# A change to a kernel

A Trainium2 kernel in raw Bass. Each change is traced through the code before it is run; then its result is given, and at the end why.

## The inputs

From the reference program:

~~~python
kernel_name = 'mk_vit_tower_d1_tok_img256_r4_9300f0'
~~~

The reference program's inputs, by name, type and shape:

~~~text
x: float32 [4, 1, 1024, 64]
L0_tok_d_gamma_batched: float32 [1024, 1024]
L0_tok_Wq: float32 [64, 64]
L0_tok_bq: float32 [64]
L0_tok_Wk: float32 [64, 64]
L0_tok_bk: float32 [64]
L0_tok_Wv: float32 [64, 64]
L0_tok_bv: float32 [64]
L0_tok_Wo: float32 [64, 64]
L0_tok_bo: float32 [64]
L0_tok_prelu_a: float32 []
L0_attn_Wx: float32 [64, 128]
L0_attn_bx: float32 [128]
L0_attn_Wbc: float32 [64, 256]
L0_attn_bbc: float32 [256]
L0_attn_Wd: float32 [64, 128]
L0_attn_bd: float32 [128]
L0_attn_Wy: float32 [128, 64]
L0_attn_by: float32 [64]
L0_ffn_gate_w: float32 [64, 16]
L0_ffn_gate_b: float32 [16]
L0_ffn_w1: float32 [16, 64, 128]
L0_ffn_w2: float32 [16, 64, 128]
L0_ffn_w3: float32 [16, 128, 64]
~~~

## The kernel

This version passes the check below. Parts that the changes do not touch are left out, as marked.

~~~python
from contextlib import ExitStack
import concourse.bass as bass
from concourse import mybir
F32 = mybir.dt.float32
BF16 = mybir.dt.bfloat16
I32 = mybir.dt.int32
ALU = mybir.AluOpType
ACT = mybir.ActivationFunctionType
AX_X = mybir.AxisListType.X
PE_ENGINE = mybir.EngineType.PE
SP_ENGINE = mybir.EngineType.SP
P = 128
NB, T, D = 4, 1024, 64
CH = 128
NE, HID = 16, 128
HALVES, UNITS = 2, 4
LAST = UNITS - 1
BH = NB // HALVES
CW = T // 2
JT = T // P
UT = BH * CW // P
TT = UT // BH
STEPS = JT
ALL_STEPS = UNITS * STEPS
DENSE_UNIT = 3
ROUTED_UNITS = (0, 1, 2)
PARTS = len(ROUTED_UNITS)
GB = 4
PAIRS = GB // 2
OWN = NE
OWN_GROUPS = OWN // GB
SHARED = 2 * UT
GROUPS = (OWN + SHARED) // GB
ROUTED = PARTS * GROUPS
def part_of(u):
    return ROUTED_UNITS.index(u)
def part_and_group(n):
    return divmod(n, GROUPS)
SHARED_NO = {n: i for i, n in enumerate(n for n in range(ROUTED) if part_and_group(n)[1] >= OWN_GROUPS)}
SHARED_AT = {i: n for n, i in SHARED_NO.items()}
DENSE = 2 * NE
ALL_GROUPS = ROUTED + DENSE
ALL_PAIRS = ALL_GROUPS // 2
EPS = 1e-5
LAST_TILES = 4
COMBINES = UT // LAST_TILES
D0, X0, B0, C0, SSMCOLS = 0, 128, 256, 384, 512
BK, BQ, BX, BB, BC, BD, PRELU, BO, BY, NVEC = 0, 1, 2, 3, 4, 5, 6, 7, 8, 9
NEG_A, NEG_BO, HALF_BD, NDER = 0, 1, 2, 3
VW, VB, VO, VCOLS = 0, 128, 256, 320
CG = P + 2 * NE
BEAT = {
    "relu": (1, 1), "sq1": (2, 2), "std1": (2, 4), "tanh_table": (6, 4), "turned": (4, 5), "tanh": (14, 6),
    "keep": (15, 11), "half": (21, 21, 27), "sqrt_table": (14, 15), "sq2": (18, 18), "std2": (18, 18, 19), "h": (20, 21),
    "center1": (2, 2), "turn": (5, 6), "d": (7, 7), "x": (8, 8), "b": (10, 12), "c": (12, 14), "out": (15, 16),
    "center2": (16, 17), "turn_h": (20, 19, 19), "count": (24, 21, 25), "owner_row": (27, 14, 35), "prelu": (0, 0),
    "var1": (0, 2), "scale1": (5, 4), "xs": (9, 10), "bx": (11, 12), "scan0": (12, 14), "scan1": (12, 15),
    "read": (13, 15), "residual": (14, 15), "var2": (17, 18, 18), "scale2": (18, 18, 19), "rows2": (18, 1), "rows2_late": (20, 1, 28),
    "logits": (19, 18, 21), "mark0": (19, 19, 21), "one0": (22, 19, 21), "mark1": (22, 20, 22), "one1": (22, 21, 22), "place": (25, 24, 27),
    "slots": (25, 24, 32), "spread": (25, 27, 33), "owners": (30, 35, 35), "weights": (24, 22, 30), "dispatch": (4, 22),
}
ROUTING = ("count", "owner_row", "place", "slots", "spread", "owners")
DENSE_WORK = ("dispatch",)
MIX_LAG = 1
MIX_BUFS = 3
PV_LAG = 3
UB = 2 * STEPS
BEATS = UNITS * UB - 2 + PV_LAG + max(at[1] for at in BEAT.values()) + 1
FIRST_PROJ_BEAT = 2
PROJ1_BEATS = {5: "V", 7: "K0", 8: "Q0", 9: "K1", 10: "Q1"}
GATE_W_BEAT = 12
SLOT_BUFS = 3
ACT_BUFS = 4
WEIGHTS_AFTER = (-2, -2, -2, -2, 3, 3, 3, 6, 7, 7, 8, 8)
GIVEN_AFTER = 10
SPREAD_AFTER = {11: (0, 1, 2, 3, 4, 5, 6, 7)}
WEIGHS = {9: 3, 10: 3, 11: 3, 12: 2, 13: 2, 14: 2, 15: 1}
X_PAIR = 4
GIVEN_PAIRS = (5, 6)
FFN_BEAT = 62
FFN_RATES = (4, 0, 0, 1, 3, 0, 0, 1, 2, 0, 2, 0, 1, 0, 0, 0, 1, 1, 2, 0, 1, 1, 4, 0, 3, 0, 1)
POOL_ORDER = ("s0", "s1", "s2", "g0", "g1", "g2")
PIECES = 4
WEIGHT_BUFS = 8
RES_BUFS = 4
GIVEN_LOADS = 8
LEAD = 2
DENSE_RUNS = (0, 0, 0, 32)
FIRST_TURN = 18
def items():
    order, e = [], 0
    for r, n in enumerate(DENSE_RUNS):
        order += [("dense", k) for k in range(e, e + n)]
        e += n
        if r < PARTS:
            order += [("routed", g) for g in range(r * GROUPS, (r + 1) * GROUPS)]
    return order
ITEMS = items()
ROUTED_POS = [ITEMS.index(("routed", g)) for g in range(ROUTED)]
DENSE_POS = [ITEMS.index(("dense", k)) for k in range(DENSE)]
COMBINE_AFTER = (16, 17, 18, 21, 24, 26)
WARM = 30
def unit_end(u):
    return UB * (u + 1) - 2 + PV_LAG
def beat_of(name, u):
    at = BEAT[name]
    return at[1] if u == LAST else at[2] if u == LAST - 1 and len(at) > 2 else at[0]
def whole_squares(which, u):
    return u == LAST or (which == 1 and u == LAST - 1)
def due(name, m):
    units = ROUTED_UNITS if name in ROUTING else (DENSE_UNIT,) if name in DENSE_WORK else range(UNITS)
    return [u for u in units if m - unit_end(u) == beat_of(name, u)]
def scores_at(m):
    step = m // 2 if m % 4 == 2 else (m + 1) // 2
    return [step] if m % 4 in (2, 3) and 0 < step < ALL_STEPS else []
def pv_at(m):
    step = 2 * (m // 4 - 1) + m % 4
    return [step] if m % 4 < 2 and 0 <= step < ALL_STEPS else []
def piece_at(n):
    return n // PIECES - LEAD, n % PIECES
def expert_pieces_at(m):
    k = m - FFN_BEAT
    if not 0 <= k < len(FFN_RATES):
        return []
    first = sum(FFN_RATES[:k])
    return [piece_at(i) for i in range(first, first + FFN_RATES[k])]
def routed_pair(i):
    kind, g = ITEMS[2 * i] if 0 <= i < ALL_PAIRS else ("", 0)
    return g // 2 if kind == "routed" else None
END_AT = tuple(DENSE_POS[(c + 1) * NE - 1] // 2 + 1 for c in range(2))
TURN_AT = (max(END_AT[0] + 1, FIRST_TURN), END_AT[1])
ADD_AT = (TURN_AT[0] + 1, TURN_AT[1])
EARLY_PIECES = sum(len(expert_pieces_at(m)) for m in range(BEATS))
def out_order():
    order = []
    routed = [(u, m) for u in ROUTED_UNITS for m in range(COMBINES)]
    for n in range(ALL_PAIRS + 2):
        order += [part for part, at in zip(routed, COMBINE_AFTER) if at == n]
        if n in ADD_AT:
            order.append((DENSE_UNIT, ADD_AT.index(n)))
    return order
OUT_ORDER = out_order()
def build_layer(nc, xT, dgT, wqk, vecs, wssm, wgate, rows, wvo, wy, w12, w3, out):
    with ExitStack() as ctx:
        def sb(name, shape, dt=F32):
            return ctx.enter_context(nc.sbuf_tensor(name, shape, dt))
        def sem(name):
            return ctx.enter_context(nc.semaphore(name))
        slots_dram = [nc.dram_tensor(f"slots{r}", [GROUPS * GB * P, D], F32).ap() for r in range(PARTS)]
        given_dram = nc.dram_tensor("given", [BH, NE, CW], F32).ap()
        results_dram = [nc.dram_tensor(f"results{r}", [GROUPS * GB * P, D], F32).ap() for r in range(PARTS)]
        xs = sb("xs", [P, HALVES, T])
        kq = sb("kq", [P, HALVES, 2, T])
        dg = sb("dg", [P, 2, JT, CW])
        v = sb("v", [P, HALVES, JT, BH, D])
        mixed = sb("mixed", [P, MIX_BUFS, BH, CW])
        hT = sb("hT", [P, 2, CW])
        squares = sb("squares", [P, UT, D])
        n1 = sb("n1", [P, UT, D])
        n2 = sb("n2", [P, 2, TT, CG])
        nT = sb("nT", [P, CW])
        relu_neg = nT
        stats = sb("stats", [P, 2, 3, UT])
        tnh = sb("tnh", [P, BH, CW])
        keep = sb("keep", [P, BH, CW])
        drive = sb("drive", [P, BH, CW])
        read = tnh
        state = sb("state", [P, BH, 2, CW])
        h = sb("h", [P, UNITS, UT, D])
        wqk_sb = sb("wqk_sb", [P, 2 * P])
        wssm_sb = sb("wssm_sb", [P, SSMCOLS])
        wgate_sb = sb("wgate_sb", [P, 2 * NE])
        cg = sb("cg", [P, CG])
        center_m, gate_w = cg[:, 0:P], cg[:, P:CG]
        wv = sb("wv", [P, P])
        wy_sb = sb("wy_sb", [P, D])
        vec = sb("vec", [P, NVEC])
        der = sb("der", [P, NDER])
        row = sb("row", [P, NE])
        row_v = sb("row_v", [P, D])
        w12_sb = sb("w12_sb", [P, NE, 2 * HID])
        w12_shared = sb("w12_shared", [P, WEIGHT_BUFS, PAIRS, 2 * HID])
        w3_sb = sb("w3_sb", [P, NE * D])
        wvo_sb = mixed[0:D, 1, 1, 0:VCOLS]
        eps = sb("eps", [P, 1])
        ones_f = sb("ones_f", [P, 1])
        spare = sb("spare", [P, 4 * UNITS])
        ident = sb("ident", [P, P])
        before = sb("before", [P, P], BF16)
        ones = sb("ones", [P, P], BF16)
        rank_of = sb("rank_of", [P, NE])
        ones16 = sb("ones16", [P, NE])
        block_at = sb("block_at", [SHARED, NE])
        iota_i = sb("iota_i", [P, NE], I32)
        zeros = sb("zeros", [P, 256])
        logits = sb("logits", [P, UT, NE])
        best = sb("best", [P, 2, UT])
        top = sb("top", [P, 2, UT, NE])
        mark = sb("mark", [P, UT, NE])
        found = sb("found", [P, 2, UT, NE])
        slot = sb("slot", [P, UT, NE])
        r_b = sb("r_b", [P, 2, UT])
        chosen = sb("chosen", [P, UT + 1, NE], BF16)
        n_int = sb("n_int", [P, NE], I32)
        first_slot = sb("first_slot", [P, NE])
        slot_f = sb("slot_f", [P, 2, UT])
        slot_i = sb("slot_i", [P, PARTS, 2, UT], I32)
        is_past = sb("is_past", [SHARED, NE])
        owner_col = sb("owner_col", [SHARED, 1])
        owner_i = sb("owner_i", [1, PARTS * SHARED], I32)
        diff = sb("diff", [P, UNITS, UT])
        half_tanh = sb("half_tanh", [P, UNITS, UT])
        weight = sb("weight", [P, UNITS, UT, 2])
        slots = sb("slots", [P, SLOT_BUFS, 2 * GB, D])
        slots_t = sb("slots_t", [P, 2, 2 * PAIRS, P])
        silu = sb("silu", [P, 2, 2, PAIRS * P])
        act = sb("act", [P, ACT_BUFS, 2, PAIRS * P])
        res = xs[:, :, :].rearrange("p h (n d) -> p h n d", d=D).rearrange("p h (c n) d -> p (h c) n d", c=RES_BUFS // HALVES)
        back_v = sb("back_v", [P, PARTS, UT, 2, D])
        nT2 = sb("nT2", [P, CW])
        dispatch = sb("dispatch", [P, 2, UT, NE])
        given_t = mixed[0:NE, 0]
        sum_t = sb("sum_t", [P, 2, CW // 2])
        weighed = dg[:, :, :, :].rearrange("p a j t -> p (a j) t")
        ring = ctx.enter_context(nc.psum_tensor("ring", [P, 4, CW], F32))
        acc = ctx.enter_context(nc.psum_tensor("acc", [P, CW], F32))
        side = ctx.enter_context(nc.psum_tensor("side", [P, 2, CW], F32))
        turn = ctx.enter_context(nc.psum_tensor("turn", [P, CW], F32))
        ld_wqk, ld_vec, ld_wvo, ld_small, ld_w3 = (sem(f"ld_{n}") for n in ("wqk", "vec", "wvo", "small", "w3"))
        ld_w12 = sem("ld_w12")
        ld_shared = [sem(f"ld_shared{i}") for i in range(WEIGHT_BUFS)]
        ld_x = [[sem(f"ld_x{hh}{c}") for c in range(2)] for hh in range(HALVES)]
        ld_dg = [sem(f"ld_dg{i}") for i in range(8)]
        zeroed = sem("zeroed")
        consts_pool, consts, der_done = sem("consts_pool"), sem("consts"), sem("der_done")
        wvo_done, wv_done = sem("wvo_done"), sem("wv_done")
        cg_done, gate_w_done = sem("cg_done"), sem("gate_w_done")
        kq_proj, kq_done, v_proj, v_done = sem("kq_proj"), sem("kq_done"), sem("v_proj"), sem("v_done")
        scores_done, mixed_done, pv_done = sem("scores_done"), sem("mixed_done"), sem("pv_done")
        relu_done, prelu_done = sem("relu_done"), sem("prelu_done")
        cen_done = [sem("cen1"), sem("cen2")]
        squared = [sem("squared1"), sem("squared2")]
        var_done = [sem("var1"), sem("var2")]
        std_done = [sem("std1"), sem("std2")]
        norm_done = [sem("norm1"), sem("norm2")]
        turned, nT_done = sem("turned"), sem("nT_done")
        d_done, x_done, b_done, c_done = sem("d_done"), sem("x_done"), sem("b_done"), sem("c_done")
        tanh_done, sig_done, keep_done = sem("tanh_done"), sem("sig_done"), sem("keep_done")
        xs_done, bx_done, scan_done, read_done = sem("xs_done"), sem("bx_done"), sem("scan_done"), sem("read_done")
        wy_done, hT2_done = sem("wy_done"), sem("hT2_done")
        logits_done = sem("logits_done")
        h2_done, h_done = sem("h2_done"), sem("h_done")
        chosen_done, count_done, count_read = sem("chosen_done"), sem("count_done"), sem("count_read")
        slot_done, owner_done = sem("slot_done"), sem("owner_done")
        spread_done, owner_row = sem("spread_done"), sem("owner_row")
        diff_done, half_done = sem("diff_done"), sem("half_done")
        raw_taken, scale_done = sem("raw_taken"), sem("scale_done")
        scattered = [sem(f"scattered{i}") for i in range(PARTS)]
        ld_slots = [sem(f"ld_slots{i}") for i in range(SLOT_BUFS)]
        sturned, sin_done = sem("sturned"), sem("sin_done")
# ... lines 261 to 272 left out
        def unit_of(u):
            return u // 2, u % 2
        def load_of_dg(th, j):
            return ld_dg[4 * th + j // 2]
        def rows_b(b):
            return slice(b * D, (b + 1) * D)
        def slots_bank(i):
            return ring[:, 0, :] if i == 0 else acc[:, :]
# ... lines 281 to 283 left out
        def given_bank(b):
            return side[0:NE, 1 - b, :]
        def turned_sum(c):
            return side[:, 1, 0:GB * D]
        def cg_tiles():
            return side[:, :, 0:2 * CG].rearrange("p k (t c) -> p k t c", c=CG)
        def count_bank(u):
            return turn[:, 0:(UT + 1) * NE]
        def owner_bank(u):
            return turn[0:1, CW - SHARED:CW]
        def own_expert(block):
            return NE - 1 - block
        def hidden_banks(n):
            return ring[:, 2 * (n % 2):2 * (n % 2) + 2, :]
        def tiles(bank):
            return bank.rearrange("p (i d) -> p i d", d=D)
        def rows2(u):
            return n2[:, u % 2, :, 0:P]
        def row2(u, i):
            return n2[:, u % 2, i // BH, i % BH * D:(i % BH + 1) * D]
        def raw_logits(u):
            return n2[:, u % 2, :, P:CG].rearrange("p t (b e) -> p t b e", b=BH)
        KQ_ORDER = ("K0", "Q0", "K1", "Q1")
        def kq_bank(hh, name):
            if hh == 0:
                return side[:, 0 if name[0] == "K" else 1, :]
            return {"K0": turn[:, :], "Q0": side[:, 0, :], "K1": side[:, 1, :], "Q1": turn[:, :]}[name]
        def v_bank(hh, c):
            return (turn[:, :], acc[:, :])[c] if hh == 0 else side[:, c, :]
        def kq_part(hh, name):
            c = int(name[1])
            return kq[:, hh, 0 if name[0] == "K" else 1, c * CW:(c + 1) * CW]
        @block.sync
        def _(sp):
            def load_x(hh, c):
                sp.dma_start(xs[:, hh, c * CW:(c + 1) * CW],
                             xT[hh * BH:(hh + 1) * BH, :, c * CW:(c + 1) * CW].rearrange("b d t -> (b d) t")
                             ).then_inc(ld_x[hh][c], 16)
            def load_dg(th, jj):
                sp.dma_start(dg[:, th, 2 * jj:2 * jj + 2, :],
                             dgT[2 * jj * P:(2 * jj + 2) * P, th * CW:(th + 1) * CW]
                             .rearrange("(a p) t -> p a t", p=P)).then_inc(ld_dg[4 * th + jj], 16)
# ... lines 326 to 346 left out
            def store_given():
                sp.wait_ge(given_done, BH)
                for b in range(BH):
                    sp.dma_start(given_dram[b], given_t[:, b, :]).then_inc(given_stored, 16)
            def spread_given(i):
                sp.wait_ge(given_stored, 16 * BH)
                sp.wait_ge(mixed_done, ALL_STEPS)
                e = slice(i * NE // GIVEN_LOADS, (i + 1) * NE // GIVEN_LOADS)
                for b in range(BH):
                    sp.dma_start(weighed[rows_b(b), e, :],
                                 given_dram[b, e, :].unsqueeze(0).broadcast_to([D, NE // GIVEN_LOADS, CW])).then_inc(ld_given[i], 16)
            def load_slots(i):
                r, g = part_and_group(2 * i)
                if g == 0:
                    sp.wait_ge(scattered[r], 16 * 2 * UT)
                if i >= SLOT_BUFS:
                    sp.wait_ge(sturned, i - SLOT_BUFS + 1)
                sp.dma_start(slots[:, i % SLOT_BUFS, :, :],
                             slots_dram[r][g * GB * P:(g + 2) * GB * P, :]
                             .rearrange("(n p) c -> p n c", p=P)).then_inc(ld_slots[i % SLOT_BUFS], 16)
            def load_weights(k):
                r, g = part_and_group(SHARED_AT[k])
                if g == OWN_GROUPS:
                    sp.wait_ge(owner_done, r + 1)
                _, owner = nc.values_load_multi_w_load_instructions(
                    owner_i[0:1, k * GB:(k + 1) * GB], engines=[SP_ENGINE], min_val=0, max_val=NE - 1,
                    skip_runtime_bounds_check_because="the owner of a block is at most NE - 1")
                if k >= WEIGHT_BUFS:
                    sp.wait_ge(hid_done, ROUTED_POS[SHARED_AT[k - WEIGHT_BUFS]] + 1)
                for j in range(GB):
                    sp.dma_start(w12_shared[rows_b(j % 2), k % WEIGHT_BUFS, j // 2, :],
                                 w12[bass.ds(owner[j] * D, D), :]).then_inc(ld_shared[k % WEIGHT_BUFS], 16)
# ... lines 379 to 390 left out
            def out_tiles(u, i0, n_tiles, b):
                hh, c = unit_of(u)
                t0, nt = c * TT + i0 // BH, n_tiles // BH
                sp.dma_start(
                    out[hh * BH + b, t0 * P:(t0 + nt) * P, :].rearrange("(t p) d -> p t d", p=P),
                    h[:, u, i0:i0 + n_tiles, :].rearrange("p (t b) d -> p t b d", b=BH)[:, :, b, :]).then_inc(out_done, 16)
# ... lines 397 to 409 left out
            def link(ins):
                n[0] += 1
                ins.then_inc(consts_pool, 1)
                pool.wait_ge(consts_pool, n[0])
# ... lines 414 to 434 left out
            def scatter(u):
                r = part_of(u)
                pool.wait_ge(zeroed, 16 * PARTS)
                pool.wait_ge(norm_done[1], u + 1)
                pool.wait_ge(slot_done, r + 1)
                for i in range(UT):
                    if i == UT // 2:
                        pool.wait_ge(scattered[r], 16 * UT)
                    for k in range(2):
                        pool.indirect_dma_start(
                            out=slots_dram[r], out_offset=bass.IndirectOffsetOnAxis(ap=slot_i[:, r, k, i:i + 1], axis=0),
                            in_=row2(u, i), in_offset=None).then_inc(scattered[r], 16)
            def gather(u):
                r = part_of(u)
                for i in range(RES_BUFS):
                    pool.wait_ge(stored[i], 16 * ((r + 1) * GROUPS // 2 // RES_BUFS))
                for i in range(UT):
                    if i == UT - 2:
                        pool.wait_ge(gathered[r * COMBINES], 16 * UT)
                    for k in range(2):
                        pool.indirect_dma_start(
                            out=back_v[:, r, i, k, :], out_offset=None, in_=results_dram[r],
                            in_offset=bass.IndirectOffsetOnAxis(ap=slot_i[:, r, k, i:i + 1], axis=0)
                        ).then_inc(gathered[r * COMBINES + i // LAST_TILES], 16)
# ... lines 459 to 466 left out
            def take_kq(hh, name):
                n = 4 * hh + KQ_ORDER.index(name)
                s.wait_ge(kq_proj, n + 1)
                col = BK if name[0] == "K" else BQ
                s.activation(kq_part(hh, name), kq_bank(hh, name), ACT.Identity, bias=vec[:, col:col + 1]).then_inc(kq_done, 1)
            def relus(u):
                s.wait_ge(pv_done, (u + 1) * STEPS)
                if u >= 1:
                    s.wait_ge(c_done, u)
                if u >= 2:
                    s.wait_ge(h2_done, u - 1)
                s.activation(hT[:, u % 2, :], acc[:, :], ACT.Relu, bias=vec[:, BO:BO + 1]).then_inc(relu_done, 1)
                s.activation(relu_neg[:, :], acc[:, :], ACT.Relu, scale=-1.0, bias=der[:, NEG_BO:NEG_BO + 1]).then_inc(relu_done, 1)
# ... lines 480 to 495 left out
            def take_raw(u):
                s.wait_ge(cen_done[1], u + 1)
                if u >= 2:
                    s.wait_ge(scattered[part_of(u - 2)], 16 * 2 * UT)
                s.activation(n2[:, u % 2].rearrange("p (k t) c -> p k t c", k=2), cg_tiles(), ACT.Copy).then_inc(raw_taken, 1)
            def norm_std(which, u):
                s.wait_ge(var_done[which], u + 1)
                s.activation(stats[:, which, 1, :], stats[:, which, 0, :], ACT.Sqrt, scale=1.0 / D,
                             bias=eps[:, 0:1]).then_inc(std_done[which], 1)
            def scale_rows(u):
                s.wait_ge(scale_done, u + 1)
                s.wait_ge(raw_taken, u + 1)
                for i in range(UT):
                    last = s.activation(row2(u, i), row2(u, i), ACT.Copy, scale=stats[:, 1, 2, i:i + 1])
                last.then_inc(norm_done[1], 1)
            def load_table(u, n, func):
                s.activation(spare[:, 4 * u + n:4 * u + n + 1], eps[:, :], func)
            def take_turned(u):
                s.wait_ge(turned, u + 1)
                s.activation(nT[:, :], turn[:, :], ACT.Copy).then_inc(nT_done, 1)
            def take_d(u):
                s.wait_ge(d_done, u + 1)
                if u >= 1:
                    s.wait_ge(wy_done, u)
                    s.wait_ge(scan_done, 2 * u)
                s.activation(tnh[:, :, :], side[:, :, :], ACT.Tanh, scale=0.5, bias=der[:, HALF_BD:HALF_BD + 1]).then_inc(tanh_done, 1)
                s.wait_ge(tanh_done, u + 1)
                s.activation(drive[:, :, :], tnh[:, :, :], ACT.Copy, scale=0.5, bias=0.5).then_inc(sig_done, 1)
            def take_keep(u):
                s.activation(keep[:, :, :], tnh[:, :, :], ACT.Copy, scale=-0.5, bias=0.5).then_inc(keep_done, 1)
            def take_h(u):
                s.wait_ge(h2_done, u + 1)
                s.activation(h[:, u].rearrange("p i d -> p (i d)"), side[:, 1, :], ACT.Copy).then_inc(h_done, 1)
            def take_x(u):
                s.wait_ge(x_turned, 1)
                s.activation(nT2[:, :], x_bank, ACT.Copy).then_inc(nT2_done, 1)
            def take_given(b):
                s.wait_ge(given_turned, b + 1)
                s.activation(given_t[:, b, :], given_bank(b), ACT.Copy).then_inc(given_done, 1)
            def take_sum(c):
                s.wait_ge(res_done, DENSE_POS[(c + 1) * NE - 1] + 1)
                s.activation(sum_t[:, c, :], sum_bank, ACT.Copy).then_inc(sum_done, 1)
            def half_tanhs(u):
                s.wait_ge(diff_done, u + 1)
                s.activation(half_tanh[:, u], diff[:, u], ACT.Tanh, scale=0.5).then_inc(half_done, 1)
            def take_slots(i):
                s.wait_ge(sturned, i + 1)
                if i >= 2:
                    s.wait_ge(hid_done, ROUTED_POS[2 * (i - 2) + 1] + 1)
                s.activation(slots_t[:, i % 2].rearrange("p n c -> p (n c)"), slots_bank(i), ACT.Copy).then_inc(sin_done, 1)
            def silus(n):
                s.wait_ge(hid_done, n + 1)
                if n >= 2:
                    s.wait_ge(act_done, n - 1)
                s.activation(silu[:, n % 2], hidden_banks(n)[:, :, 0:PAIRS * P], ACT.Silu).then_inc(silu_done, 1)
            def take_result(i):
                s.wait_ge(res_done, ROUTED_POS[2 * i + 1] + 1)
                if i >= RES_BUFS:
                    s.wait_ge(stored[i % RES_BUFS], 16 * (i // RES_BUFS))
                s.activation(res[:, i % RES_BUFS].rearrange("p n d -> p (n d)"), result_bank, ACT.Copy).then_inc(res_read, 1)
                r, g = part_and_group(2 * i)
                s.wait_ge(res_read, i + 1)
                s.dma_start(results_dram[r][g * GB * P:(g + 2) * GB * P, :]
                            .rearrange("(n p) d -> p n d", p=P), res[:, i % RES_BUFS]).then_inc(stored[i % RES_BUFS], 16)
# ... lines 560 to 624 left out
        def _(pe):
            def warm_up(n):
                for i in range(n):
                    pe.matmul(ring[:, 0, 0:P], ones[:, :], ones[:, :], start=True, stop=True)
# ... lines 629 to 644 left out
            def project_v(hh, c):
                pe.wait_ge(wv_done, 2 if c == 0 else 3)
                if hh == 1:
                    pe.wait_ge(kq_done, 4)
                pe.wait_ge(ld_x[hh][c], 16)
                for j in range(JT // 2):
                    x0 = c * CW + j * P
                    mm = pe.matmul(v_bank(hh, c)[:, j * P:(j + 1) * P], xs[:, hh, x0:x0 + P], wv[:, :], start=True, stop=True)
                mm.then_inc(v_proj, 1)
# ... lines 654 to 696 left out
            def turn_norm(u):
                pe.wait_ge(norm_done[0], u + 1)
                rows_ = n1[:, :, :].rearrange("p (t b) d -> p t (b d)", b=BH)
                for t in range(TT):
                    mm = pe.transpose(turn[:, t * P:(t + 1) * P], rows_[:, t, :], ident[:, :])
                mm.then_inc(turned, 1)
            def product(col, done):
                for b in range(BH):
                    mm = pe.matmul(side[:, b, :], wssm_sb[rows_b(b), col:col + CH], nT[rows_b(b), :], start=True, stop=True)
                mm.then_inc(done, 1)
            def product_d(u):
                pe.wait_ge(nT_done, u + 1)
                if u == 0:
                    pe.wait_ge(ld_small, 64)
                    pe.wait_ge(kq_done, 8)
                    pe.wait_ge(gate_w_done, 1)
                else:
                    pe.wait_ge(h_done, u)
                product(D0, d_done)
            def product_x(u):
                pe.wait_ge(tanh_done, u + 1)
                product(X0, x_done)
            def product_b(u):
                pe.wait_ge(xs_done, u + 1)
                product(B0, b_done)
            def product_c(u):
                pe.wait_ge(bx_done, u + 1)
                product(C0, c_done)
            def ssm_out(u):
                pe.wait_ge(read_done, u + 1)
                for b in range(BH):
                    mm = pe.matmul(side[rows_b(b), 0, :], wy_sb[:, :], read[:, b, :], start=True, stop=True)
                mm.then_inc(wy_done, 1)
            def center2(u):
                pe.wait_ge(hT2_done, u + 1)
                for t in range(TT):
                    mm = pe.matmul(side[:, t // 2, t % 2 * CG:(t % 2 + 1) * CG], hT[:, u % 2, t * P:(t + 1) * P], cg[:, :],
                                   start=True, stop=True)
                mm.then_inc(cen_done[1], 1)
            def turn_h(u):
                pe.wait_ge(raw_taken, u + 1)
                for t in range(TT):
                    mm = pe.transpose(side[:, 1, t * P:(t + 1) * P], hT[:, u % 2, t * P:(t + 1) * P], ident[:, :])
                mm.then_inc(h2_done, 1)
            def count(u):
                r = part_of(u)
                pe.wait_ge(chosen_done, r + 1)
# ... lines 744 to 756 left out
            def owner_rows(u):
                r = part_of(u)
                pe.wait_ge(spread_done, r + 1)
                pe.wait_ge(count_read, r + 1)
                if r == PARTS - 1:
                    pe.wait_ge(*turn_free[0])
                    turn_free[0] = (owner_done, PARTS)
                pe.matmul(owner_bank(u), owner_col[0:SHARED, :], ident[0:SHARED, 0:SHARED],
                          start=True, stop=True).then_inc(owner_row, 1)
            owner = {}
            turn_free = [(nT_done, UNITS)]
            def turn_slots(i):
                if i == 0:
                    pe.wait_ge(mixed_done, ALL_STEPS - 1)
                if i == 1:
                    pe.wait_ge(relu_done, 2 * UNITS)
                pe.wait_ge(ld_slots[i % SLOT_BUFS], 16 * (i // SLOT_BUFS + 1))
                if i >= 2:
                    pe.wait_ge(sin_done, i)
                for q in range(2 * PAIRS):
                    mm = pe.transpose(slots_bank(i)[:, q * P:(q + 1) * P],
                                      slots[:, i % SLOT_BUFS, 2 * q:2 * q + 2, :].rearrange("p n d -> p (n d)"), ident[:, :])
                mm.then_inc(sturned, 1)
            def turn_x(u):
                pe.wait_ge(norm_done[1], u + 1)
                rows_ = rows2(u)
                for t in range(TT):
                    mm = pe.transpose(x_bank[:, t * P:(t + 1) * P], rows_[:, t, :], ident[:, :])
                mm.then_inc(x_turned, 1)
# ... lines 786 to 829 left out
            def turn_given(b):
                pe.wait_ge(dispatch_done, 1)
                if b == 0:
                    pe.wait_ge(h_done, UNITS)
                else:
                    pe.wait_ge(nT2_done, 1)
                for t in range(TT):
                    mm = pe.transpose(given_bank(b)[:, t * P:(t + 1) * P], dispatch[:, 0, t * BH + b, :], ident[:, :])
                mm.then_inc(given_turned, 1)
            def hidden_dense(p):
                c, e = divmod(ITEMS[p][1], NE)
                if c == 0:
                    pe.wait_ge(weighed_done, e + 1)
                pe.wait_ge(act_done, p - 1)
                cols = slice(c * PAIRS * P, (c + 1) * PAIRS * P)
                for part in range(2):
                    for b in range(BH):
                        x = weighed[rows_b(b), e, cols] if part else nT2[rows_b(b), cols]
                        mm = pe.matmul(hidden_banks(p)[:, b, part * PAIRS * P:(part + 1) * PAIRS * P],
                                       w12_sb[rows_b(b), e, part * HID:(part + 1) * HID], x, start=True, stop=True)
                mm.then_inc(hid_done, 1)
            def result_dense(p):
                c, e = divmod(ITEMS[p][1], NE)
                if c == 0 and e == 0:
                    pe.wait_ge(given_done, BH)
                if c == 1 and e == 0:
                    pe.wait_ge(sum_done, 1)
                pe.wait_ge(act_done, p + 1)
                for b in range(BH):
                    mm = pe.matmul(sum_bank[rows_b(b), :], w3_sb[:, e * D:(e + 1) * D], act[:, p % ACT_BUFS, b, :],
                                   start=e == 0, stop=e == NE - 1)
                mm.then_inc(res_done, 1)
            def turn_sum(c):
                pe.wait_ge(sum_done, c + 1)
                if c == 1:
                    pe.wait_ge(summed, 1)
                for t in range(PAIRS):
                    mm = pe.transpose(turned_sum(c)[:, t * P:(t + 1) * P], sum_t[:, c, t * P:(t + 1) * P], ident[:, :])
                mm.then_inc(sum_turned, 1)
# ... lines 869 to 897 left out
            for m in range(BEATS):
# ... lines 899 to 913 left out
                if m == GATE_W_BEAT:
                    pe.wait_ge(ld_small, 64)
                    pe.wait_ge(kq_done, 6)
                    pe.matmul(side[:, 0, 0:2 * NE], center_m[:, :], wgate_sb[:, :], start=True, stop=True).then_inc(cg_done, 1)
                for u in due("count", m):
                    count(u)
                for u in due("owner_row", m):
                    owner_rows(u)
                for u in due("center2", m):
                    center2(u)
                for u in due("turn_h", m):
                    turn_h(u)
                for u in due("center1", m):
                    center1(u)
# ... lines 928 to 944 left out
        def _(dve):
            steps = [0]
            def link(ins):
                steps[0] += 1
                ins.then_inc(dve_step, 1)
                dve.wait_ge(dve_step, steps[0])
            def row_of(r, n):
                return r[:, :].unsqueeze(1).broadcast_to([P, n, r.shape[1]])
            def take_v(hh, c):
                dve.wait_ge(v_proj, 2 * hh + c + 1)
                dve.tensor_tensor(v[:, hh, c * JT // 2:(c + 1) * JT // 2].rearrange("p j b d -> p (j b) d"),
                                  tiles(v_bank(hh, c)), row_of(row_v, JT), ALU.add).then_inc(v_done, 1)
            def mix(step):
                u, j = divmod(step, STEPS)
                if u < 2 and j % 2 == 0:
                    dve.wait_ge(load_of_dg(u, j), 16)
                dve.wait_ge(scores_done, step + 1)
                if step >= MIX_BUFS:
                    dve.wait_ge(pv_done, step - MIX_BUFS + 1)
                r = 2 * (step % 2)
                dve.tensor_tensor(mixed[:, step % MIX_BUFS], ring[:, r:r + 2, :],
                                  dg[:, u % 2, j, :].unsqueeze(1).broadcast_to([P, BH, CW]), ALU.mult).then_inc(mixed_done, 1)
            def prelu(u):
                dve.wait_ge(relu_done, 2 * u + 2)
                dve.scalar_tensor_tensor(out=hT[:, u % 2, :], in0=relu_neg[:, :], scalar=der[:, NEG_A:NEG_A + 1],
                                         in1=hT[:, u % 2, :], op0=ALU.mult, op1=ALU.add).then_inc(prelu_done, 1)
            def norm_var(which, u):
                dve.wait_ge(squared[which], sum(whole_squares(which, v) for v in range(u + 1)))
                dve.tensor_reduce(stats[:, which, 0, :], squares[:, :, :], AX_X, ALU.add).then_inc(var_done[which], 1)
# ... lines 974 to 991 left out
            def ssm_xs(u):
                dve.wait_ge(x_done, u + 1)
                dve.wait_ge(sig_done, u + 1)
                dve.scalar_tensor_tensor(out=drive[:, :, :], in0=side[:, :, :], scalar=vec[:, BX:BX + 1], in1=drive[:, :, :],
                                         op0=ALU.add, op1=ALU.mult).then_inc(xs_done, 1)
            def ssm_bx(u):
                dve.wait_ge(b_done, u + 1)
                dve.wait_ge(xs_done, u + 1)
                dve.scalar_tensor_tensor(out=drive[:, :, :], in0=side[:, :, :], scalar=vec[:, BB:BB + 1], in1=drive[:, :, :],
                                         op0=ALU.add, op1=ALU.mult).then_inc(bx_done, 1)
            def ssm_scan(u, b):
                dve.wait_ge(bx_done, u + 1)
                dve.wait_ge(keep_done, u + 1)
                if u >= 2:
                    dve.wait_ge(read_done, u - 1)
                start = 0.0 if u % 2 == 0 else state[:, b, 0, CW - 1:CW]
                dve.tensor_tensor_scan(state[:, b, u % 2, :], keep[:, b, :], drive[:, b, :], start,
                                       ALU.mult, ALU.add).then_inc(scan_done, 1)
            def ssm_read(u):
                dve.wait_ge(c_done, u + 1)
                dve.wait_ge(scan_done, 2 * u + 2)
                dve.scalar_tensor_tensor(out=read[:, :, :], in0=side[:, :, :], scalar=vec[:, BC:BC + 1],
                                         in1=state[:, :, u % 2, :], op0=ALU.add, op1=ALU.mult).then_inc(read_done, 1)
            def residual(u):
                dve.wait_ge(wy_done, u + 1)
                dve.scalar_tensor_tensor(out=hT[:, u % 2, :], in0=side[:, 0, :], scalar=vec[:, BY:BY + 1], in1=hT[:, u % 2, :],
                                         op0=ALU.add, op1=ALU.add).then_inc(hT2_done, 1)
            def take_logits(u):
                dve.wait_ge(raw_taken, u + 1)
                dve.wait_ge(scale_done, u + 1)
                scale = stats[:, 1, 2, :].rearrange("p (t b) -> p t b", b=BH).unsqueeze(3).broadcast_to([P, TT, BH, NE])
                link(dve.tensor_tensor(logits[:, :, :].rearrange("p (t b) e -> p t b e", b=BH), raw_logits(u), scale, ALU.mult))
                dve.tensor_tensor(logits[:, :, :], logits[:, :, :], row_of(row, UT), ALU.add).then_inc(logits_done, 1)
            full = [P, UT, NE]
            def choose_marks(u, k):
                if k == 0:
                    dve.wait_ge(logits_done, u + 1)
                link(dve.tensor_reduce(best[:, k], logits[:, :, :], AX_X, ALU.max))
                link(dve.tensor_tensor(mark[:, :, :], logits[:, :, :], best[:, k].unsqueeze(2).broadcast_to(full), ALU.is_equal))
                link(dve.tensor_tensor(mark[:, :, :], mark[:, :, :], rank_of[:, :].unsqueeze(1).broadcast_to(full), ALU.mult))
            def choose_one(u, k):
                link(dve.tensor_reduce(r_b[:, k], mark[:, :, :], AX_X, ALU.max))
                link(dve.tensor_tensor(top[:, k], mark[:, :, :], r_b[:, k].unsqueeze(2).broadcast_to(full), ALU.is_equal))
                if k == 0:
                    link(dve.scalar_tensor_tensor(out=logits[:, :, :], in0=top[:, 0], scalar=-3e38, in1=logits[:, :, :],
                                                  op0=ALU.mult, op1=ALU.add))
                    return
                if u != DENSE_UNIT:
                    if part_of(u) >= 1:
                        dve.wait_ge(count_done, part_of(u))
                    dve.tensor_tensor(chosen[:, 0:UT, :], top[:, 0], top[:, 1], ALU.add).then_inc(chosen_done, 1)
                dve.tensor_tensor(diff[:, u], best[:, 0], best[:, 1], ALU.subtract).then_inc(diff_done, 1)
            def place(u):
                n = UT * NE
                dve.wait_ge(count_done, part_of(u) + 1)
                ranks = count_bank(u)[:, 0:n].rearrange("p (i e) -> p i e", e=NE)
                link(dve.tensor_scalar(n_int[:, :], count_bank(u)[:, n:n + NE], 1.0, float(P - 1), ALU.max, ALU.add))
                link(dve.tensor_scalar(n_int[:, :], n_int[:, :], -P, None, ALU.bitwise_and))
                link(dve.tensor_tensor_scan(first_slot[:, 1:NE], ones16[:, 1:NE], n_int[:, 0:NE - 1], 0.0, ALU.mult, ALU.add))
                link(dve.scalar_tensor_tensor(out=slot[:, :, :], in0=ranks, scalar=float(P),
                                              in1=first_slot[:, :].unsqueeze(1).broadcast_to(full), op0=ALU.is_ge, op1=ALU.mult))
                dve.scalar_tensor_tensor(out=slot[:, :, :], in0=ranks, scalar=-float(P), in1=slot[:, :, :],
                                         op0=ALU.add, op1=ALU.add).then_inc(count_read, 1)
            def give_slots(u):
                r = part_of(u)
                dve.wait_ge(count_read, r + 1)
                link(dve.tensor_tensor(found[:, :, :, :], top[:, :, :, :],
                                       slot[:, :, :].unsqueeze(1).broadcast_to([P, 2, UT, NE]), ALU.mult))
                link(dve.tensor_reduce(slot_f[:, :, :], found[:, :, :, :], AX_X, ALU.add))
                dve.scalar_tensor_tensor(out=slot_i[:, r], in0=r_b[:, :, :], scalar=float(P), in1=slot_f[:, :, :],
                                         op0=ALU.mult, op1=ALU.add).then_inc(slot_done, 1)
            def spread(u):
                r = part_of(u)
                link(dve.tensor_tensor(is_past[:, :], first_slot[0:SHARED, :], block_at[:, :], ALU.is_le))
                if r >= 1:
                    dve.wait_ge(owner_row, r)
                dve.tensor_reduce(owner_col[:, :], is_past[:, :], AX_X, ALU.add).then_inc(spread_done, 1)
            def owners(u):
                r = part_of(u)
                dve.wait_ge(owner_row, r + 1)
                of_part = owner_i[:, r * SHARED:(r + 1) * SHARED]
                link(dve.tensor_scalar(of_part, owner_bank(u), -1.0, None, ALU.add))
                dve.tensor_scalar(of_part, of_part, NE - 1, None, ALU.bitwise_and).then_inc(owner_done, 1)
            def weights(u):
                dve.wait_ge(half_done, u + 1)
                for k in range(2):
                    link(dve.tensor_scalar(weight[:, u, :, k], half_tanh[:, u], 0.5 - k, 0.5, ALU.mult, ALU.add))
            def gated(n):
                dve.wait_ge(silu_done, n + 1)
                if n >= ACT_BUFS:
                    dve.wait_ge(res_done, n - ACT_BUFS + 1)
                dve.tensor_tensor(act[:, n % ACT_BUFS], hidden_banks(n)[:, :, PAIRS * P:2 * PAIRS * P], silu[:, n % 2],
                                  ALU.mult).then_inc(act_done, 1)
            def dispatches(u):
                for k in range(2):
                    link(dve.tensor_tensor(dispatch[:, k], top[:, k], weight[:, u, :, k].unsqueeze(2).broadcast_to(full), ALU.mult))
                dve.tensor_tensor(dispatch[:, 0], dispatch[:, 0], dispatch[:, 1], ALU.add).then_inc(dispatch_done, 1)
            def weigh(e):
                dve.wait_ge(ld_given[e // (NE // GIVEN_LOADS)], 16 * BH)
                dve.wait_ge(nT2_done, 1)
                dve.tensor_tensor(weighed[:, e, :], weighed[:, e, :], nT2[:, :], ALU.mult).then_inc(weighed_done, 1)
            def add_sum(c):
                i = slice(c * GB, (c + 1) * GB)
                dve.wait_ge(sum_turned, c + 1)
                dve.wait_ge(h_done, DENSE_UNIT + 1)
                dve.tensor_tensor(h[:, DENSE_UNIT, i], h[:, DENSE_UNIT, i], tiles(turned_sum(c)), ALU.add).then_inc(summed, 1)
# ... lines 1098 to 1111 left out
            def combine(r, m):
                u = ROUTED_UNITS[r]
                i = slice(m * LAST_TILES, (m + 1) * LAST_TILES)
                dve.wait_ge(gathered[r * COMBINES + m], 16 * 2 * LAST_TILES)
                dve.wait_ge(h_done, u + 1)
                got = back_v[:, r, i]
                link(dve.tensor_tensor(got, got, weight[:, u, i, :].unsqueeze(3).broadcast_to([P, LAST_TILES, 2, D]), ALU.mult))
                link(dve.tensor_tensor(h[:, u, i], h[:, u, i], got[:, :, 0, :], ALU.add))
                dve.tensor_tensor(h[:, u, i], h[:, u, i], got[:, :, 1, :], ALU.add).then_inc(combined, 1)
# ... lines 1121 to 1132 left out
            for m in range(BEATS):
# ... lines 1134 to 1140 left out
                if m == GATE_W_BEAT:
                    dve.wait_ge(cg_done, 1)
                    dve.tensor_copy(gate_w[:, :], side[:, 0, 0:2 * NE]).then_inc(gate_w_done, 1)
                for u in due("place", m):
                    place(u)
                for u in due("slots", m):
                    give_slots(u)
                for u in due("spread", m):
                    spread(u)
                for u in due("owners", m):
                    owners(u)
                for u in due("weights", m):
                    weights(u)
                for u in due("dispatch", m):
                    dispatches(u)
                for u in due("var2", m):
                    if whole_squares(1, u):
                        norm_var(1, u)
                for u in due("scale2", m):
                    norm_scale(1, u)
                for u in due("logits", m):
                    take_logits(u)
                for k in range(2):
                    for u in due(f"mark{k}", m):
                        choose_marks(u, k)
                    for u in due(f"one{k}", m):
                        choose_one(u, k)
                for u in due("prelu", m):
                    prelu(u)
                if LAST in due("var1", m):
                    norm_var(0, LAST)
# ... lines 1172 to 1188 left out
def kernel(**inputs):
# ... lines 1190 to 1192 left out
    def a(name):
        return np.asarray(inputs[name])
    def both(m):
        return np.concatenate([m, m], axis=0)
    def diagonal(m):
        z = np.zeros_like(m)
        return np.concatenate([np.concatenate([m, z], axis=1), np.concatenate([z, m], axis=1)], axis=0)
# ... lines 1200 to 1218 left out
    args = [nc.dram_tensor(k, m.shape, mybir.dt.from_np(m.dtype), kind="ExternalInput").ap() for k, m in arrays.items()]
    out = nc.dram_tensor("out", (NB, T, D), F32, kind="ExternalOutput").ap()
# ... lines 1221 to 1224 left out
~~~

## The check

Each version is built for the chip and then run in the instruction-level simulator with its race detector on. The run must end, and the outputs must be finite and agree with the reference within bounds. A version can fail by a data race, a semaphore race, a deadlock, NaN or inf, wrong values, a read of memory that it has not written, or a refusal by the build. The simulator fills memory that was never written with NaN and refuses most reads of bytes that still belong to an earlier tile.

## Change 1, to the kernel above

~~~diff
--- before.py
+++ after.py
@@ -53,11 +53,11 @@
     "relu": (1, 1), "sq1": (2, 2), "std1": (2, 4), "tanh_table": (6, 4), "turned": (4, 5), "tanh": (14, 6),
     "keep": (15, 11), "half": (21, 21, 27), "sqrt_table": (14, 15), "sq2": (18, 18), "std2": (18, 18, 19), "h": (20, 21),
     "center1": (2, 2), "turn": (5, 6), "d": (7, 7), "x": (8, 8), "b": (10, 12), "c": (12, 14), "out": (15, 16),
-    "center2": (16, 17), "turn_h": (20, 19, 19), "count": (24, 21, 25), "owner_row": (27, 14, 35), "prelu": (0, 0),
+    "center2": (16, 17), "turn_h": (20, 19, 19), "count": (24, 21, 25), "owner_row": (31, 14, 35), "prelu": (0, 0),
     "var1": (0, 2), "scale1": (5, 4), "xs": (9, 10), "bx": (11, 12), "scan0": (12, 14), "scan1": (12, 15),
     "read": (13, 15), "residual": (14, 15), "var2": (17, 18, 18), "scale2": (18, 18, 19), "rows2": (18, 1), "rows2_late": (20, 1, 28),
-    "logits": (19, 18, 21), "mark0": (19, 19, 21), "one0": (22, 19, 21), "mark1": (22, 20, 22), "one1": (22, 21, 22), "place": (25, 24, 27),
-    "slots": (25, 24, 32), "spread": (25, 27, 33), "owners": (30, 35, 35), "weights": (24, 22, 30), "dispatch": (4, 22),
+    "logits": (19, 18, 21), "mark0": (19, 19, 21), "one0": (22, 19, 21), "mark1": (22, 20, 22), "one1": (22, 21, 22), "place": (26, 24, 27),
+    "slots": (30, 24, 32), "spread": (31, 27, 33), "owners": (32, 35, 35), "weights": (24, 22, 30), "dispatch": (4, 22),
 }
 ROUTING = ("count", "owner_row", "place", "slots", "spread", "owners")
 DENSE_WORK = ("dispatch",)
~~~

### Trace

1. The diff changes one dictionary and only the first entries, which `beat_of` uses for units 0 and 1. PE `owner_row` moves 27→31 (`turn` bank columns 496:512; semaphores `spread_done`, `count_read`, `owner_row`). DVE `place` moves 25→26 (`first_slot`, `slot`, `count_read`). DVE `slots` moves 25→30 (`found`, `slot_f`, `slot_i`, `slot_done`). DVE `spread` moves 25→31 (`is_past`, `owner_col`, `spread_done`). DVE `owners` moves 30→32 (`owner_i`, `owner_done`). Units 2 and 3 keep their beats, and shapes do not change.

2. Beats by hand. `unit_end(u)` is 16(u+1)+1, giving 17, 33, 49, 65. Unit 0: count 41, place 43, slots 47, spread 48, owner_row 48, owners 49. Unit 1: 57, 59, 63, 64, 64, 65. Unit 2: 74, 76, 81, 82, 84, 84, as before.

3. `place` one beat later: does anything overwrite the count bank first? It waits `count_done` ≥ 1, and unit 0's next `turn` writer on PE is `owner_rows`, which has `pe.wait_ge(count_read, r + 1)`. Turn_norm of unit 2 comes only at beat 54. Closed by that wait.

4. `slots` five beats later: are `top`, `r_b` and `slot` still unit 0's at beat 47? Unit 1 rewrites `r_b` and `top` in `one0` at 33+22=55 and `slot` in `place` at 59. For unit 1, slots is at 63 and unit 2's `one0` is at 49+21=70. All of these are on DVE, whose queue the Trainium skill describes as strict FIFO. The values are intact.

5. Consumers of `slot_done`: `take_raw(2)` waits `scattered[0]`, fed by `scatter`, which needs `slot_done` ≥ 1 from beat 47. Unit 2's center2 is at 65, so this is well ahead. `take_raw(3)` needs `slot_done` ≥ 2 from beat 63, with center2 at 82. No cycle follows here.

6. The `turn` bank after owners: `owners(0)` reads it at DVE beat 49. Turn_norm(2) waits `norm_done[0]`, whose producer `norm_scale` is left out; scale1 for unit 2 is beat 54. Unit 1: owners 65, unit 3's scale1 at 69. The count of unit 1 waits `chosen_done` from beat 55. The margin shrinks, but the order stays.

7. Now `spread` and `owner_row` share beat 48. `owner_rows(0)` does `pe.wait_ge(spread_done, r + 1)`, so PE stops at its beat 48 until DVE has reached its own beat 48. Can DVE get there without anything PE issues from that point on? Unit 1's DVE work nearby: `scan0` 45, `read` 46, `residual` 33+14=47. `residual(1)` starts with `dve.wait_ge(wy_done, u + 1)`, that is `wy_done` ≥ 2.

8. Who raises `wy_done` to 2? `ssm_out(1)`, under "out", at 33+15=48 on PE: the same PE beat as `owner_rows(0)`. So DVE, in beat 47, cannot pass `residual(1)` until PE issues an instruction of beat 48, while `spread(0)` sits behind it in beat 48. What remains is the order inside PE's beat.

9. PE's printed order is gate weights, count, owner_row, center2, turn_h, center1. The call for "out" is in a left-out part, either before (899 to 913) or after (928 to 944). The first part stands where projections, scores and PV would go. The second follows center1 and has space for turn, d, x, b, c and out. The placement after is the likely one, though no printed line fixes it.

10. With "out" after `owner_row`: PE waits for `spread_done` ≥ 1; DVE waits for `wy_done` ≥ 2; each increment sits behind the other's wait. Nothing else increments either one. The former beats were safe: spread 42 and owner_row 44, both before DVE reached residual at 47.

11. Unit 1 repeats it: residual(2) at 63, out(2) at 64, spread(1) and owner_row(1) at 64. Unit 2 keeps spread 82 and owner_row 84, while residual(3) is 80 and out(3) is 81, so no such knot.

12. Forecast: no overwritten operand or unordered bank access appears. The one serious fault is the cycle at beat 48 between PE's `spread_done` wait and DVE's `wy_done` wait. It is met on every schedule if "out" follows `owner_row` within the beat, and the run would stop there. The remaining doubt is that left-out order.

Verdict before the run: it deadlocks (chance of passing: 12 in 100).

### Result

The version deadlocked.

~~~text
DeadlockException: Deadlock detected!
simulate(): machine quiescent with 8 timeline(s) still parked — deadlock:
  Core 0: PE waits for DVE, DVE waits for PE.
  Core 0: PE is stuck at I-1765 (EventSemaphore, just before kernel.py:764): spread_done (Sem176) is 0 and must be >= 1. DVE I-3342 (TensorReduce, kernel.py:1068) would add 1, but comes 2 instructions after I-3339, where DVE is stuck; 2 more instructions would add to it.
  Core 0: DVE is stuck at I-3339 (TensorScalarPtr, kernel.py:1017): wy_done (Sem166) is 1 and must be >= 2. PE I-1769 (Matmult, kernel.py:728) would add 1, but comes 3 instructions after I-1765, where PE is stuck; 2 more instructions would add to it.
  Core 0: SP is stuck at I-81 (TensorLoad, kernel.py:371): owner_done (Sem175) is 0 and must be >= 1. DVE I-3349 (TensorScalarPtr, kernel.py:1074) would add 1, but comes 6 instructions after I-3339, where DVE is stuck; 2 more instructions would add to it.
  Core 0: PL is stuck at I-706 (EventSemaphore, just before kernel.py:444): norm2 (Sem152) is 1 and must be >= 2. ACT I-1113 (Activation, kernel.py:509) would add 1, but comes 32 instructions after I-1074, where ACT is stuck; 2 more instructions would add to it.
  Core 0: ACT is stuck at I-1074 (EventSemaphore, just before kernel.py:478): pv_done (Sem140) is 23 and must be >= 24. PE I-1772 (Matmult, kernel.py:681) would add 1, but comes 5 instructions after I-1765, where PE is stuck; 8 more instructions would add to it.
~~~

## Trying a fix

Steps 7 to 10 found it: PE I-1765 waits for `spread_done` 1, DVE I-3339 in `residual` for `wy_done` 2, which PE I-1769 would raise. `owner_row` 31 sets it off. Step 11 gives unit 1's repeat. Beat 32 puts both waits behind `out` and keeps the delay.

~~~diff
--- before.py
+++ after.py
@@ -54,5 +54,5 @@
     "keep": (15, 11), "half": (21, 21, 27), "sqrt_table": (14, 15), "sq2": (18, 18), "std2": (18, 18, 19), "h": (20, 21),
     "center1": (2, 2), "turn": (5, 6), "d": (7, 7), "x": (8, 8), "b": (10, 12), "c": (12, 14), "out": (15, 16),
-    "center2": (16, 17), "turn_h": (20, 19, 19), "count": (24, 21, 25), "owner_row": (31, 14, 35), "prelu": (0, 0),
+    "center2": (16, 17), "turn_h": (20, 19, 19), "count": (24, 21, 25), "owner_row": (32, 14, 35), "prelu": (0, 0),
     "var1": (0, 2), "scale1": (5, 4), "xs": (9, 10), "bx": (11, 12), "scan0": (12, 14), "scan1": (12, 15),
     "read": (13, 15), "residual": (14, 15), "var2": (17, 18, 18), "scale2": (18, 18, 19), "rows2": (18, 1), "rows2_late": (20, 1, 28),
~~~

PE now issues `out` of unit 1 at beat 48 before `owner_rows(0)` at 49; for unit 1 the beats are 64 and 65. The message puts `spread` only two instructions behind `residual`, so DVE then reaches it. `owners` shares beats 49 and 65 with `owner_row`; a left-out PE wait on later DVE work is the remaining risk. The `turn` bank's writes by `turn_norm`, at 54 and 71, likely still follow `scale1` after `owners`. Chance of passing: 88 in 100.

The patched version passed the check.

The pass confirms that `owner_row` at 32 removes the deadlock for units 0 and 1; the patched version was not run on a chip. It cures the fault and adds no wait. It gives up the one-beat gap before `owners`. "`owner_row` 31 sets it off" is half of the cause: `spread` at 31 is the other half, since it puts the increment behind `residual(1)`, and with it `owner_row` at its former 27 would wait ahead of `out` as well. "puts both waits behind `out`" holds for the waits of `owner_rows`; `wy_done` is still waited for at beat 47. `spread` at 29 would be another place, untried. The order after `scale1` was partly a guess at left-out lines.

## Why change 1 failed

The rule, from the code and the message: on in-order queues, a wait must not precede an instruction on which its producer's engine depends to reach the awaited increment. In the kernel before the change, `spread` fell at beat 42 and `owner_row` at 44, ahead of `residual(1)` at 47. A chip would hang too: the Trainium skill's page "Debugging Trainium Hangs" names unsatisfiable semaphore waits as a usual cause.

The trace in hindsight. The forecast was right, and steps 7 to 10 decided it. Step 9 rested on left-out lines: it called it likely that "out" follows `owner_row` within PE's beat, and the message confirms that order. Step 11's repeat for unit 1 recounts correctly but was not run, since the run stopped at unit 0; the patched version puts `owner_row` of unit 1 at 65, after "out" at 64. The beats in step 2 recount correctly.

To carry over. When a beat in a static schedule is moved, check for each cross-engine wait that the producer's engine can reach the increment without anything the waiting engine issues later, including the order of calls inside one shared beat.
